# A change to a kernel

A Trainium2 kernel in raw Bass. Each change is traced through the code before it is run; then its result is given, and at the end why.

## The inputs

The reference program's inputs, by name, type and shape:

~~~text
x: float32 [8, 256, 256]
ctx_1024: float32 [8, 256, 256]
mask_1x1xSxS2_ik0: int32 [1, 1, 256, 256]
L0_attn_Wq: float32 [256, 256]
L0_attn_bq: float32 [256]
L0_attn_Wk: float32 [256, 256]
L0_attn_bk: float32 [256]
L0_attn_Wv: float32 [256, 256]
L0_attn_bv: float32 [256]
L0_attn_Wo: float32 [256, 256]
L0_attn_bo: float32 [256]
L0_xattn_Wv: float32 [256, 256]
L0_xattn_bv: float32 [256]
L0_xattn_Wk: float32 [256, 256]
L0_xattn_bk: float32 [256]
L0_xattn_Wq: float32 [256, 256]
L0_xattn_bq: float32 [256]
L0_xattn_Wo: float32 [256, 256]
L0_xattn_bo: float32 [256]
L0_ffn_Wg: float32 [256, 8]
L0_ffn_W1: float32 [8, 256, 1024]
L0_ffn_b1: float32 [8, 1024]
L0_ffn_W2: float32 [8, 1024, 256]
L0_ffn_b2: float32 [8, 256]
~~~

## The kernel

This version passes the check below. Parts that the changes do not touch are left out, as marked.

~~~python
from contextlib import ExitStack
from functools import partial
import concourse.bass as bass
from concourse import mybir
F32 = mybir.dt.float32
F32R = mybir.dt.float32r
BF16 = mybir.dt.bfloat16
I32 = mybir.dt.int32
U32 = mybir.dt.uint32
ALU = mybir.AluOpType
ACT = mybir.ActivationFunctionType
AX = mybir.AxisListType
P = 128
NB = 8
S = 256
# ... lines 16 to 40 left out
class Step:
# ... lines 42 to 48 left out
    def inside(self, count):
        return not isinstance(self.v, int) or 0 <= self.v < count
LAST_BATCH = Step((NB - 1) // 2, (NB - 1) % 2)
def pipeline(eng, count, lag, body, first):
    for n in range(first):
        body(Step(n // 2, n % 2))
    pairs = (count - first) // 2
# ... lines 56 to 58 left out
    for n in range(first + 2 * pairs, count + lag):
        body(Step(n // 2, n % 2))
def wait_count(eng, sem, count, apart):
    if apart is not None and not isinstance(count, int):
        register, passed = apart
        eng.reg_mov(register, count)
        count = eng.snap(register)
        eng.wait_ge(passed, 16)
    eng.wait_ge(sem, count)
# ... lines 68 to 72 left out
    def wait(self, eng, step, k=None, apart=None):
# ... lines 74 to 82 left out
    def wait(self, eng, step, apart=None):
# ... lines 84 to 96 left out
def sem(core, name):
    return core.ctx.enter_context(core.nc.semaphore(name))
def event(core, name, per=1):
    return Event(sem(core, name), per)
def dma_event(core, name, per=1):
    return ParityDma([sem(core, f"{name}{i}") for i in range(2)], per)
def run(core):
    nc, t = core.nc, core.t
    core.psum = [core.ctx.enter_context(nc.psum_tensor(f"bank{i}", [P, 512], F32)) for i in range(8)]
    top = nc.sbuf_usable_end
    core.base = (nc.sbuf_base + 63) // 64 * 64
    core.cursor = core.base
    core.top = top
# ... lines 110 to 119 left out
    for name, (engine, setup, finish) in programs.items():
        @engine
        def _(eng, name=name, setup=setup, finish=finish):
# ... lines 123 to 129 left out
def buffer(core, name, free, dt=F32, parts=P):
# ... lines 131 to 149 left out
    core.cursor = place(NE - 3)
    plan_even_stacks(core)
    assert core.cursor <= place(NE - EARLY)
    core.cursor = places
    plan_odd_stacks(core)
    assert core.cursor <= place(NE - 3)
    core.cursor = zone
    plan_late_experts(core, late_end)
    assert core.cursor <= places
    core.cursor = places
    core.experts_w = buffer(core, "experts_w", [NE * PLACE])
def plan_shared(core):
    sb = partial(buffer, core)
    core.ident = sb("ident", [P])
    core.ones = sb("ones", [P])
    core.x2 = sb("x2", [TT, D])
    core.logits = sb("logits", [TT, NE])
    core.gate_w = sb("gate_w", [KT, NE])
    core.top8 = sb("top8", [TT, 8])
    core.idx8 = sb("idx8", [TT, 8], U32)
    core.tile_expert = sb("tile_expert", [MAX_TILES + 1], I32)
    core.tile_loads = sb("tile_loads", [MAX_TILES + 1], I32)
    core.tile_col = sb("tile_col", [MAX_TILES + 1], I32)
    core.stats = sb("stats", [3, KT, 6])
    core.moments = sb("moments", [3, KT, 2])
    core.rstd = sb("rstd", [3, KT])
    core.minus_half = sb("minus_half", [KT])
    core.neg_ksq = sb("neg_ksq", [KT])
    core.r_den = sb("r_den", [KT])
    core.bias_col = {k: sb("bias_" + "_".join(k), [KT])
# ... lines 180 to 182 left out
    core.w = {}
    core.tr_hi, core.tr_lo = [None] * 3, [None] * 3
    core.tr_hi[2], core.tr_lo[2] = sb("tr_hi2", [KT, S], F32R), sb("tr_lo2", [KT, S], F32R)
    core.w["xattn", "Wo"] = (sb("xattnWoh", [KT, D], F32R), sb("xattnWol", [KT, D], F32R))
    core.xn_ffn = sb("xn_ffn", [KT, D])
    core.xf_t = sb("xf_t", [KT, S])
def plan_early(core):
    sb = partial(buffer, core)
    core.neg_half = sb("neg_half", [P])
    for i in range(2):
        core.tr_hi[i], core.tr_lo[i] = sb(f"tr_hi{i}", [KT, S], F32R), sb(f"tr_lo{i}", [KT, S], F32R)
    for n in ("q", "p"):
        core.hi[n], core.lo[n] = sb(n + "_hi", [KT, S], F32R), sb(n + "_lo", [KT, S], F32R)
# ... lines 196 to 199 left out
    core.bias_row = {k: sb("bias_" + "_".join(k), [D])
# ... lines 201 to 203 left out
    core.q_stack, core.k_stack, core.v_aug = ([sb(f"{n}0", shape, dt), None] for n, shape, dt in (
        ("q_stack", [KT, H // KT, S], F32R), ("k_stack", [H // KT, S], F32R), ("v_aug", [KT, H, 32], F32)))
    core.hi["k"], core.lo["k"] = sb("k_hi", [KT, S], F32R), sb("k_lo", [KT, S], F32R)
def plan_odd_stacks(core):
    sb = partial(buffer, core)
    core.q_stack[1] = sb("q_stack1", [KT, H // KT, S], F32R)
    core.k_stack[1] = sb("k_stack1", [H // KT, S], F32R)
    core.v_aug[1] = sb("v_aug1", [KT, H, 32])
    core.exp_ring = sb("exp_ring", [8, 2, S])
    core.heads_t = sb("heads_t", [4, S])
    core.heads = sb("heads", [KT, D])
    core.value_bias = core.heads[:, 0, :].rearrange("p (m n) -> p m n", m=KT)
    core.ident_bf = sb("ident_bf", [P], BF16)
    core.mask_q = sb("mask_q", [KT, S], BF16)
    core.mask_k = sb("mask_k", [KT, S], BF16)
    core.max_hi = sb("max_hi", [S], F32R)
    core.max_lo = sb("max_lo", [S], F32R)
    core.one_rows = core.max_hi[0:1, :]
    core.row_max = sb("row_max", [KT, H])
    core.r_heads = sb("r_heads", [KT, H])
    for n in ("cq", "ck"):
        core.hi[n], core.lo[n] = sb(n + "_hi", [KT, S], F32R), sb(n + "_lo", [KT, S], F32R)
    core.ctx_in = sb("ctx_in", [KT, D])
    core.xn = sb("xn", [KT, D])
    core.xn_cross = sb("xn_cross", [KT, D])
    core.x1 = sb("x1", [KT, D])
    core.full = sb("full", [KT, S])
    core.mask_int = core.full[:, :, :].bitcast(I32)
    core.q_sq, core.k_sq = sb("q_sq", [KT, S]), sb("k_sq", [KT, S])
    core.prob = sb("prob", [KT, S])
def plan_late_experts(core, late_end):
    sb = partial(buffer, core)
    core.hid_t = [sb(f"hid_t{i}", [FT, P]) for i in range(2)]
    core.y = [sb(f"y{i}", [D]) for i in range(2)]
    start = core.cursor
    row_hot, tile_vals = sb("row_hot", [count(1), P], F32R), sb("tile_vals", [count(1), 3, *col_shape(1)], F32R)
    end, core.cursor = core.cursor, start
    core.filler = sb("filler", [2, NE // 2, P])
    assert core.cursor <= end
    core.cursor = start + KT * S * 4
    assert core.cursor == late_end
    core.b1_rows = sb("b1_rows", [P])
    core.cursor = end
    core.b1_cols = sb("b1_cols", [NE * FT])
    core.b2_row = sb("b2_row", [NE * D])
    core.slots_in = [sb(f"slots_in{i}", [D]) for i in range(2)]
    core.slots_t = [sb(f"slots_t{i}", [KT, P]) for i in range(2)]
    core.b1_tile = [sb(f"b1_tile{i}", [FT]) for i in range(2)]
    core.gather_now = [sb(f"gather_now{i}", [1], U32) for i in range(2)]
    core.scatter_now = [sb(f"scatter_now{i}", [1], U32) for i in range(2)]
    core.iota_f = sb("iota_f", [P])
    core.iota_p = sb("iota_p", [TT], I32)
    core.token_f = sb("token_f", [TT])
    core.strict = sb("strict", [P])
    core.choice = sb("choice", [TT, 2])
    core.onehot = sb("onehot", [2, TT, NE])
    core.both = sb("both", [TT, NE])
    start = core.cursor
    core.totals = sb("totals", [TT, NE])
    core.within = sb("within", [TT, NE])
    core.running = [sb(f"running{i}", [TT, NE]) for i in range(2)]
    end, core.cursor = core.cursor, start
    core.cmp_tiles = sb("cmp_tiles", [LAST, NE - 1])
    core.jumps = sb("jumps", [LAST, NE - 1])
    assert core.cursor <= end
    core.cursor = start
    core.tmp = sb("tmp", [3, COLS[1] + 1])
    assert core.cursor <= end
    core.cursor = start
    core.iota_i = sb("iota_i", [P], I32)
    core.cursor = end
    core.rank = sb("rank", [TT, NE])
    core.picked = sb("picked", [2, TT, NE])
    core.slot = sb("slot", [2, TT])
    core.slot_int, core.tile_int, core.row_int = (sb(n, [2, TT], I32) for n in ("slot_int", "tile_int", "row_int"))
    core.slot_tile = sb("slot_tile", [2, TT])
    core.slot_row = sb("slot_row", [2, TT])
    core.first_count = sb("first_count", [NE])
    core.cmp_count = sb("cmp_count", [NE, 16])
    core.own_tiles = sb("own_tiles", [NE])
    core.tiles_of = [sb(f"tiles_of{i}", [NE]) for i in range(2)]
    core.taken_to = sb("taken_to", [NE])
    core.taken = sb("taken", [NE])
    core.jump = sb("jump", [NE])
    core.expert_f = sb("expert_f", [LAST])
    core.loads_f = sb("loads_f", [LAST])
    core.col_f = sb("col_f", [LAST])
    core.delta = sb("delta", [TT])
# ... lines 292 to 295 left out
    core.local_hot = [sb(f"local_hot{g}", [count(g), LOCAL[g]]) for g in range(2)]
    core.local_vals = [sb(f"local_vals{g}", [3, count(g), LOCAL[g]]) for g in range(2)]
# ... lines 298 to 308 left out
    core.row_hot = ([sb(f"row_hot{i}", [count(0), P], F32R) for i in range(2)], [row_hot])
    core.tile_vals = ([sb(f"tile_vals{i}", [count(0), 3, *col_shape(0)], F32R) for i in range(2)], [tile_vals])
    assert core.cursor <= end
    core.cursor = end
def count(g):
# ... lines 314 to 355 left out
def setup_sync(core, e):
# ... lines 357 to 360 left out
    for i, (m, n) in enumerate(WEIGHTS):
        loads(core, e, raw_weight(core, i), t[f"L0_{m}_{n}"].rearrange("(k p) n -> p k n", p=P),
                   E[("weights", "weights_value", "weights_cross", "weights_last")[i // 2]])
def setup_constants(core, e):
# ... lines 365 to 367 left out
    for (m, n), dst in core.bias_row.items():
        row = t[f"L0_{m}_{n}"].rearrange("(a n) -> a n", a=1)
        loads(core, e, dst[:, :], row.partition_broadcast(P), sem)
    loads(core, e, core.gate_w[:, :, :], t["L0_ffn_Wg"].rearrange("(k p) n -> p k n", p=P), sem)
def bias_columns(core, e, key, sem):
    (m, n), dst = key, core.bias_col[key]
    with core.nc.allow_non_contiguous_dma("256 bias values, one per partition"):
        for k in range(KT):
            if m == "xattn":
                col = core.t[f"L0_{m}_{n}"].rearrange("(i c d o) -> c d i o", c=KT, d=HD, o=1)[k]
            else:
                col = core.t[f"L0_{m}_{n}"][k * P:(k + 1) * P].rearrange("(p o) -> p o", o=1)
# ... lines 380 to 393 left out
def setup_scalar(core, e):
# ... lines 395 to 400 left out
    e.activation(core.mask_k[:, :, :], core.psum[7][:, :], ACT.Copy).then_inc(E["masks_ready"], 1)
def setup_gpsimd(core, e):
# ... lines 403 to 411 left out
    e.tensor_copy(core.ident_bf[:, :], core.ident[:, :]).then_inc(pool, 1)
# ... lines 413 to 429 left out
                        .to_broadcast([1, H // KT, S])).then_inc(E["prior_pool"], 16)
    for p in range(2):
        e.memset(core.q_stack[p][:, :, :, :].bitcast(F32), 0.0).then_inc(E["stacks_zero"], 1)
def setup_vector(core, e):
    E = core.E
    e.wait_ge(E["mask_in"], 16)
    e.tensor_scalar(core.mask_q[:, :, :], core.mask_int, 0.0, MASKED, ALU.is_equal, ALU.mult)\
        .then_inc(E["neg_mask"], 1)
def setup_tensor(core, e):
    E = core.E
    e.wait_ge(E["const_pool"], 11)
    e.wait_ge(E["neg_mask"], 1)
    for kt in range(KT):
        for qt in range(KT):
            mm = e.matmul(core.psum[7][:, kt * S + qt * P:kt * S + (qt + 1) * P],
                          core.mask_q[:, qt, kt * P:(kt + 1) * P], core.ident_bf[:, :], start=True, stop=True)
    mm.then_inc(E["neg_mask"], 1)
def split_weights(core, name, e, first, count, loads_sem, loads_count):
    E, pieces = core.E, weight_pieces(core)
    if name == "scalar":
        e.wait_ge(E[loads_sem], loads_count)
    for i in range(first, first + count):
        raw, hi, lo = pieces[i]
        if name == "scalar":
            e.activation(hi, raw, ACT.Copy).then_inc(E["weights_split"], 1)
        elif name == "vector":
            e.wait_ge(E["weights_split"], i + 1)
            e.tensor_tensor(lo, raw, hi.bitcast(F32), ALU.subtract).then_inc(E["const_vec"], 1)
    if name == "tensor" and first == 0:
        e.wait_ge(E["const_vec"], count)
def setup_over(core, e):
    E = core.E
    e.wait_ge(E["prior_pool"], 64)
    e.wait_ge(E["value_ones"], 2)
    e.wait_ge(E["consts_in"], 16 * 10)
def combine_values(core, name, e, part):
    E = core.E
    raw_v, raw_o = (raw_weight(core, WEIGHTS.index(("attn", n))) for n in ("Wv", "Wo"))
    value_t = core.heads_t[:, 0:KT, :]
    hi, lo = core.w["attn", "Wvo"]
    if name == "tensor":
        if part == 0:
            e.wait_ge(E["weights_value"], 32)
            e.wait_ge(E["masks_ready"], 1)
            for m in range(KT):
                for k in range(KT):
                    mm = e.transpose(core.psum[7][:, m * D + k * P:m * D + (k + 1) * P],
                                     raw_v[:, k, m * P:(m + 1) * P], core.ident[:, :])
            mm.then_inc(E["value_t"], 1)
        elif part == 1:
            e.wait_ge(E["value_t_copied"], 1)
            for k in range(KT):
                for m in range(KT):
                    mm = e.matmul(core.psum[3][:, k * D:(k + 1) * D], value_t[:, m, k * P:(k + 1) * P],
                                  raw_o[:, m, :], start=m == 0, stop=m == KT - 1)
            mm.then_inc(E["value_product"], 1)
        else:
            e.wait_ge(E["value_bias"], KT)
            for m in range(KT):
                mm = e.matmul(core.psum[4][:, 0:D], core.value_bias[:, m, :], raw_o[:, m, :],
                              start=m == 0, stop=m == KT - 1)
            mm.then_inc(E["bias_product"], 1)
            e.wait_ge(E["value_lo"], 1)
    elif name == "scalar":
        if part == 0:
            e.wait_ge(E["value_t"], 1)
            e.activation(value_t, core.psum[7][:, :], ACT.Copy).then_inc(E["value_t_copied"], 1)
        elif part == 1:
            e.wait_ge(E["value_product"], 1)
            e.activation(hi[:, :, :], core.psum[3][:, :], ACT.Copy).then_inc(E["value_hi"], 1)
    elif name == "vector":
        if part == 1:
            e.wait_ge(E["value_hi"], 1)
            e.tensor_tensor(lo[:, :, :], core.psum[3][:, :], hi[:, :, :].bitcast(F32), ALU.subtract)\
                .then_inc(E["value_lo"], 1)
            e.wait_ge(E["consts_in"], 16 * 10)
            for m in range(KT):
                e.tensor_scalar(core.value_bias[:, m, :], core.ones[:, :], core.bias_col["attn", "bv"][:, m:m + 1],
                                None, ALU.mult).then_inc(E["value_bias"], 1)
        elif part == 2:
# ... lines 510 to 518 stand in the diff
    if name != "gpsimd":
        at(-1, st_normalise, 0)
    split_weights(core, name, eng, 0, 2, "weights", 16 * 2)
    at(-1, st_transpose, "xnT")
    combine_values(core, name, eng, 0)
    split_weights(core, name, eng, 2, 4, "weights_cross", 16 * 2)
    if name == "scalar":
        eng.wait_ge(core.E["consts_first"], 16 * 4)
    at(-1, st_project, "k")
    at(-1, st_project, "q")
    combine_values(core, name, eng, 1)
    at(-1, st_key_norms)
# ... lines 531 to 536 stand in the diff
def attention(core, name, eng, it):
    def at(lag, fn, *args):
        b = it.back(lag)
        if b.inside(NB):
            fn(core, name, eng, b, it, *args)
    def scores(lag, *tiles):
        for n in tiles:
            at(lag, st_scores, n)
    def exps(lag, *tiles):
        for n in tiles:
            at(lag, st_exps, n)
    if name == "sync":
        if it.v == 1:
            for x in range(EARLY):
                load_expert(core, eng, x, core.E["experts_in"])
        if it.v >= 0:
            at(0, st_project, "ck")
            at(0, st_project, "cq")
        at(-1, st_normalise, 0)
        if it.v == -1:
            setup_constants(core, eng)
            core.e["p_q"].wait(eng, it.back(-1))
            rows = core.t["x"].rearrange("b (t p) d -> p (b t) d", p=P)
            loads(core, eng, core.x2[:, 2 * KT:, :], rows[:, 2 * KT:, :], core.E["x_rest"])
        at(3, st_output)
        at(3, st_normalise, 2)
        at(1, st_maxima)
        if it.v == NB:
            experts_sync(core, eng)
        elif it.v == NB + 1:
            experts_rest_sync(core, eng)
        return
    choosing, placing = it.v == NB, it.v == NB + 1
    if it.v == -1:
        first_iteration(core, name, eng, it)
        return
    if it.v > 0:
        at(0, st_rbf)
    elif name in ("tensor", "scalar"):
        setup_over(core, eng)
    at(-1, st_moments, 0)
    scores(1, 3)
    at(3, st_output)
    exps(2, 0, 1)
    at(0, st_rbf_split)
    at(3, st_moments, 2)
    if choosing and name == "gpsimd":
        routing_gpsimd(core, eng)
    if choosing and name == "vector":
        memory_over(core, eng)
        routing_choice(core, eng, 0)
    if placing and name == "vector":
# ... lines 589 to 594 stand in the diff
        table_product(core, eng, 0, 0)
    at(2, st_weighted, 0)
    exps(2, 7)
    at(0, st_moments, 1)
    exps(2, 8, 9)
    at(0, st_normalise, 1)
    exps(2, 10)
    if choosing and name == "tensor":
        prefix_product(core, eng, 0)
    if placing and name == "tensor":
# ... lines 605 to 610 stand in the diff
    at(2, st_weighted, 1)
    exps(2, 12)
    if placing and name == "tensor":
        table_product(core, eng, 0, 2)
    at(-1, st_normalise, 0)
    exps(2, 13, 14, 15)
    at(3, st_normalise, 2)
    if choosing and name == "scalar":
        routing_exp(core, eng, 0)
    if choosing and name == "vector":
        routing_counts(core, eng, 0)
        first_tiles(core, eng)
    if placing and name == "tensor":
        table_product(core, eng, 0, 3)
        b1_transpose(core, eng)
    if placing and name == "vector":
        routing_table(core, eng, 0, 2)
# ... lines 628 to 635 stand in the diff
    at(-1, st_project, "k")
    scores(1, 10, 11)
    at(-1, st_project, "q")
    at(-1, st_value)
    at(-1, st_key_norms)
    at(2, st_weighted, 3)
    scores(1, 12, 13)
    at(3, st_router_transpose)
# ... lines 644 to 649 stand in the diff
    scores(0, 0, 1, 2)
    if choosing and name == "vector":
        routing_slots(core, eng, 0)
        routing_table(core, eng, 0, 0)
def bank_free(eng, b, *readers):
    for event, back, k in readers:
        if b.back(back).inside(NB):
            event.wait(eng, b.back(back), k)
            return
def st_moments(core, name, eng, b, it, n):
    stats, eps_done, rstd_done, done = (core.e[f"ln{n}{x}"] for x in ("_stats", "_eps", "_rstd", ""))
    if name == "vector":
        src = core.x1[:, :, :] if n == 1 else x2_of(core, b)
        if n == 0:
            if isinstance(b.v, int) and b.v < 2:
                eng.wait_ge(core.E[f"x_first{b.v}"], 16)
            else:
                eng.wait_ge(core.E["x_rest"], 16)
        elif n == 1:
            core.e["x1"].wait(eng, b, apart=core.apart)
        else:
            core.e["x2"].wait(eng, b, apart=core.apart)
        for t in range(KT):
            stats.at(eng.bn_stats(core.stats[:, n, t, :], src[:, t, :]))
        for t in range(KT):
            stats.wait(eng, b, t, apart=core.apart)
            stats.at(eng.bn_aggr(core.moments[:, n, t, :], core.stats[:, n, t, :]))
    elif name == "gpsimd":
        stats.wait(eng, b, apart=core.apart)
        eps_done.at(eng.tensor_scalar(core.rstd[:, n, :], core.moments[:, n, :, 1], EPS, None, ALU.add))
        eps_done.wait(eng, b)
        rstd_done.at(eng.tensor_tensor(core.rstd[:, n, :], core.rstd[:, n, :], core.minus_half[:, :], ALU.pow))
def st_normalise(core, name, eng, b, it, n):
    rstd_done, done = core.e[f"ln{n}_rstd"], core.e[f"ln{n}"]
    if name == "vector":
        src = core.x1[:, :, :] if n == 1 else x2_of(core, b)
        dst = (core.xn, core.xn_cross, core.xn_ffn)[n]
        rstd_done.wait(eng, b)
        if n == 0:
            core.e["p_xnT"].wait(eng, b.back(1))
        elif n == 1:
            core.e["p_xcT"].wait(eng, b.back(1))
        else:
            core.e["p_xfT"].wait(eng, b.back(1))
            core.xn_stored.wait(eng, b.back(1))
        for t in range(KT):
            done.at(eng.tensor_scalar(dst[:, t, :], src[:, t, :], core.moments[:, n, t, 0:1],
                                      core.rstd[:, n, t:t + 1], ALU.subtract, ALU.mult))
    elif name == "gpsimd" and n == 0:
        bias = core.bias_row["attn", "bo"][:, :].rearrange("p (o n) -> p o n", o=1).to_broadcast([P, KT, D])
        done.wait(eng, b)
        if isinstance(b.v, int) and b.v == 0:
            eng.wait_ge(core.E["output_bias"], 1)
        core.e["xb"].at(eng.tensor_tensor(x2_of(core, b), x2_of(core, b), bias, ALU.add))
    elif name == "sync" and n == 0:
        core.e["p_ctxT"].wait(eng, b.back(1), apart=core.apart)
        rows = core.t["ctx_1024"].rearrange("b (t p) d -> b p t d", p=P)
        core.ctx_loaded.at(eng.dma_start(core.ctx_in[:, :, :], rows[b.v]), b)
    elif name == "sync" and n == 2:
        store_normalised(core, eng, b)
def store_normalised(core, eng, b):
    core.e["ln2"].wait(eng, b, apart=core.apart)
    rows = core.xn_dram.rearrange("(b t p) d -> b p t d", p=P, t=KT)
    core.xn_stored.at(eng.dma_start(rows[b.v], core.xn_ffn[:, :, :]), b)
def st_transpose(core, name, eng, b, it, which):
    src, bank, res = {
        "xnT": (core.xn, 2, 0), "hT": (core.heads, 2, 2),
        "ctxT": (core.ctx_in, 2, 1), "xcT": (core.xn_cross, 1, 0),
    }[which]
    done, hi, lo = (core.e[x] for x in (f"p_{which}", f"{which}_hi", f"{which}_lo"))
    ps = core.psum[bank]
    if name == "tensor":
        if which == "xnT":
            bank_free(eng, b, (core.e["ctxT_lo"], 1, 0))
        elif which == "hT":
            bank_free(eng, b, (core.e["gate"], 1, 0), (core.e["v_split"], -3, 0))
        elif which == "ctxT":
            bank_free(eng, b, (core.e["hT_lo"], 3, 0), (core.e["v_split"], 0, 0))
        elif which == "xcT":
            core.e["x1"].wait(eng, b, 0)
# ... lines 730 to 761 left out
def split_product(eng, out, left, right, skip=False, start=True, stop=True):
    terms = [(lh, rh) for (lh, _), (rh, _) in zip(left, right)]
    terms += [(lh, rl) for (lh, _), (_, rl) in zip(left, right)]
    terms += [(ll, rh) for (_, ll), (rh, _) in zip(left, right)]
# ... lines 766 to 769 left out
def st_project(core, name, eng, b, it, which):
# ... lines 771 to 778 left out
    ps = core.psum[bank]
# ... lines 780 to 842 left out
def st_value(core, name, eng, b, it):
    ps = core.psum[2]
# ... lines 845 to 862 left out
def st_key_norms(core, name, eng, b, it):
    ps = core.psum[1]
# ... lines 865 to 876 left out
def st_rbf(core, name, eng, b, it):
    ps = core.psum[0]
# ... lines 879 to 909 left out
def st_rbf_out(core, name, eng, b, it):
    banks = (core.psum[1], core.psum[0])
# ... lines 912 to 937 left out
def st_cross_value(core, name, eng, b, it):
    ps = core.psum[1]
# ... lines 940 to 957 left out
def st_scores(core, name, eng, b, it, n):
    q_stack, k_stack = core.q_stack[b.p], core.k_stack[b.p]
    i, c = n // 2, n % 2
    ps = core.psum[3 + n % 4]
    if name == "tensor":
# ... lines 963 to 971 left out
        eng.matmul(ps[:, :], core.ident_bf[:, :], core.mask_q[:, :, :], start=True, stop=False,
# ... lines 973 to 984 left out
def st_maxima(core, name, eng, b, it):
    ps = core.psum[0]
# ... lines 987 to 1009 left out
def st_exps(core, name, eng, b, it, n):
    rows = QROWS + 2
    i, c = n // 2, n % 2
    ps = core.psum[3 + n % 4]
    if name == "tensor":
# ... lines 1015 to 1022 left out
        eng.matmul(ps[:, :], core.ident_bf[:, :], core.mask_k[:, :, :], start=True, stop=False,
# ... lines 1024 to 1037 left out
def st_weighted(core, name, eng, b, it, g):
    ps = core.psum[7]
# ... lines 1040 to 1059 left out
def st_heads_transposed(core, name, eng, b, it):
    for qt in range(KT):
        ps = core.psum[qt]
# ... lines 1063 to 1086 left out
def st_output(core, name, eng, b, it):
    ps = core.psum[1]
# ... lines 1089 to 1109 left out
def st_router_transpose(core, name, eng, b, it):
    ps = core.psum[2]
# ... lines 1112 to 1123 left out
def st_router(core, name, eng, b, it):
    ps = core.psum[2]
# ... lines 1126 to 1181 left out
def prefix_banks(core, g):
    ps = core.psum[(0, 7)[g]]
# ... lines 1184 to 1193 left out
def table_product(core, e, g, c):
# ... lines 1195 to 1198 left out
    for tt in range(count(g)):
        mm = e.matmul(core.psum[(0, 7)[g]][:, 0:3 * COLS[g]], core.row_hot[g][buf][:, tt, :],
                      core.tile_vals[g][buf][:, tt, :, :, :].rearrange("p a e t -> p (a e t)"),
                      start=c == 0 and tt == 0, stop=c == 3 and tt == count(g) - 1)
    mm.then_inc(r["table"], 1)
def b1_transpose(core, e):
    r, n = core.r, NE * FT
    e.wait_ge(r["b1_in"], 16 * NE)
    e.transpose(core.psum[0][:, 2 * P:2 * P + n], core.b1_rows[0:n, :], core.ident[0:n, 0:n]).then_inc(r["b1_t"], 1)
# ... lines 1208 to 1293 left out
def filler_product(core, e, half):
    e.wait_ge(core.r["counted"], 2)
    e.wait_ge(core.r["filler"], half + 1)
    for x in range(NE // 2):
        col = 3 * P + half * NE // 2 + x
        for tt in range(2):
            mm = e.matmul(core.psum[7][:, col:col + 1], core.filler[:, tt, x, :], core.token_f[:, tt:tt + 1],
                          start=tt == 0, stop=tt == 1)
    mm.then_inc(core.r["filled"], 1)
def filler_columns(core, e):
    e.wait_ge(core.r["filled"], 2)
    link(core, e.tensor_copy(core.first_ids[:, :], core.psum[7][:, 3 * P:3 * P + NE]))
# ... lines 1306 to 1379 left out
def routing_table(core, e, g, c):
    r, j, n, width = core.r, c // 2, count(g), LOCAL[g]
# ... lines 1382 to 1404 left out
def routing_index(core, e, g):
# ... lines 1406 to 1410 left out
    ps = core.psum[(0, 7)[g]][:, 0:3 * COLS[g]].rearrange("p (a c) -> p a c", a=3)
    link(core, e.tensor_copy(core.table[g][:, :, 0:COLS[g]], ps))
    if g == 0:
        link(core, e.tensor_copy(core.b1_cols[:, :], core.psum[0][:, 2 * P:2 * P + NE * FT]))
# ... lines 1415 to 1539 left out
def ex_rows_t(core, name, eng, b):
    ps = core.psum[0]
# ... lines 1542 to 1559 left out
def ex_hidden(core, name, eng, b):
    half_tiles = FT // 2
    banks = [core.psum[3 + 2 * b.p + half] for half in range(2)]
# ... lines 1563 to 1591 left out
def ex_out(core, name, eng, b):
    ps = core.psum[1 + b.p]
# ... lines 1594 to 1628 left out
INPUTS = ["x", "ctx_1024", "mask_1x1xSxS2_ik0"] + [
    f"L0_{m}_{n}" for m in ("attn", "xattn") for n in ("Wq", "bq", "Wk", "bk", "Wv", "bv", "Wo", "bo")] + [
# ... lines 1631 to 1643 left out
~~~

## The check

Each version is built for the chip and then run in the instruction-level simulator with its race detector on. The run must end, and the outputs must be finite and agree with the reference within bounds. A version can fail by a data race, a semaphore race, a deadlock, NaN or inf, wrong values, a read of memory that it has not written, or a refusal by the build. The simulator fills memory that was never written with NaN and refuses most reads of bytes that still belong to an earlier tile.

## Change 1, to the kernel above

~~~diff
--- before.py
+++ after.py
@@ -510,9 +510,14 @@
             e.wait_ge(E["bias_product"], 1)
             row = core.bias_row["attn", "bo"]
             e.tensor_tensor(row[:, :], core.psum[4][:, 0:D], row[:, :], ALU.add).then_inc(E["output_bias"], 1)
+def keep_going(core, name, eng, count):
+    if name == "tensor":
+        for _ in range(count):
+            eng.matmul(core.psum[6][:, :], core.ident_bf[:, :], core.mask_q[:, :, :], start=True, stop=True)
 def first_iteration(core, name, eng, it):
     def at(lag, fn, *args):
         fn(core, name, eng, it.back(lag), it, *args)
+    keep_going(core, name, eng, 7)
     at(-1, st_moments, 0)
     if name == "gpsimd":
         setup_stacks(core, eng)
@@ -531,6 +536,7 @@
     at(-1, st_rbf)
     combine_values(core, name, eng, 2)
     at(-1, st_value)
+    keep_going(core, name, eng, 4)
     split_weights(core, name, eng, 6, 2, "weights_last", 16 * 2)
     if name == "gpsimd":
         at(-1, st_normalise, 0)
@@ -589,6 +595,8 @@
         routing_table(core, eng, 0, 1)
     at(0, st_transpose, "ctxT")
     exps(2, 2, 3, 4)
+    if it.v in (0, 1):
+        keep_going(core, name, eng, 5)
     at(0, st_rbf_out)
     exps(2, 5, 6)
     if placing and name == "tensor":
@@ -605,6 +613,8 @@
         table_product(core, eng, 0, 1)
     if it.v == 0 and name == "tensor":
         eng.wait_ge(core.E["const_vec"], len(weight_pieces(core)))
+    if it.v in (0, 1):
+        keep_going(core, name, eng, 2)
     at(0, st_project, "ck")
     exps(2, 11)
     at(0, st_transpose, "xcT")
@@ -628,8 +638,12 @@
         routing_table(core, eng, 0, 3)
         routing_index(core, eng, 0)
     scores(1, 4, 5)
+    if it.v == 0:
+        keep_going(core, name, eng, 4)
     at(0, st_project, "cq")
     at(-1, st_transpose, "xnT")
+    if it.v == 0:
+        keep_going(core, name, eng, 4)
     scores(1, 6)
     at(2, st_weighted, 2)
     scores(1, 7, 8, 9)
@@ -644,6 +658,8 @@
     at(2, st_heads_transposed)
     scores(1, 14, 15)
     at(3, st_router)
+    if it.v == 0:
+        keep_going(core, name, eng, 3)
     at(0, st_cross_value)
     at(1, st_maxima)
     at(2, st_transpose, "hT")
~~~

### Trace

1. The diff, hunk by hunk.
- Hunk 1: adds `keep_going`, which on `tensor` issues `count` matmuls into `core.psum[6][:, :]` from `ident_bf` and `mask_q`, `start=True, stop=True`, with no wait and no increment. It calls it with 7 at the head of `first_iteration` (`it.v == -1`).
- Hunk 2: 4 more in `first_iteration`, after `st_value`.
- Hunk 3: 5 after `exps(2, 2, 3, 4)` for `it.v` 0 and 1.
- Hunk 4: 2 before `st_project "ck"` for `it.v` 0 and 1.
- Hunk 5: for `it.v == 0`, 4 after `scores(1, 4, 5)` and 4 before `scores(1, 6)`.
- Hunk 6: 3 after `st_router` for `it.v == 0`, which is after `scores(1, 14, 15)`.
No buffer, semaphore or wait is added or removed.

2. Legality of the new matmul. The output is bank 6, `[P, 512]` F32, one whole bank, written by TensorE. `ident_bf` is `[P]` BF16 per partition; `mask_q` is `[KT, S]` BF16. `setup_scalar` copies `core.psum[7][:, :]` (512 columns) into `mask_k` of `[KT, S]`, so KT·S = 512 and KT = 2. The Trainium skill, "PSUM — Partial Sum Buffer", allows one matmul at most 512 fp32 output columns; 512 fits. The operands equal those of `eng.matmul(ps[:, :], core.ident_bf[:, :], core.mask_q[:, :, :], start=True, stop=False,` in `st_scores`. That call carries further arguments on a line left out, so whether the builder needs one of them for a bank rewritten without a read is not printed. No space is taken.

3. Are the inputs written before the first read? `mask_q` is written in `setup_vector` with `.then_inc(E["neg_mask"], 1)`, and `setup_tensor` has `e.wait_ge(E["neg_mask"], 1)`. `ident_bf` is written in `setup_gpsimd` with `.then_inc(pool, 1)`, and `setup_tensor` has `e.wait_ge(E["const_pool"], 11)` before its own matmul reads `core.ident_bf[:, :]`. The binding of `pool` and the count to 11 are left out. Both waits stand on the tensor queue ahead of every new matmul, which closes the first read. Both buffers are in `plan_odd_stacks` and are read later by `st_scores`, `ident_bf` by `st_exps` too; the new reads end at `it.v == 1`, well before `experts_sync` at `it.v == NB`.

4. Loop form. `attention` already evaluates `it.v == 1`, `it.v >= 0` and `it.v > 0` as Python conditions, so `it.v in (0, 1)` makes the same kind of comparison. `pipeline` traces its first trips with integer steps through `for n in range(first)`; the value of `first` is left out. The existing `if it.v == 1:` expert load needs trip 1 traced as an integer step too. Nothing new arises here.

5. Who else uses bank 6? The printed users are `core.psum[3 + n % 4]` in `st_scores` and `st_exps`, which gives bank 6 for n = 3, 7, 11, 15, and `ex_hidden` with `3 + 2 * b.p + half`, in the expert phase. `combine_values` uses banks 7, 3 and 4. The bank table of `st_project` is left out. Printed stages outside the score ring use banks 0, 1, 2 and 7.

6. Trip `it.v == -1`. The printed calls of `first_iteration` hold no `scores` or `exps`. The 7 and the 4 matmuls meet no printed reader of bank 6.

7. Which batch does a lag name? `Step.back` is left out, so it is derived from use. `core.e["p_xnT"].wait(eng, b.back(1))` guards the overwrite of `xn` against the previous batch, so `back(lag)` is v − lag. In `first_iteration`, `it.back(-1)` gives batch 0, and `st_normalise` tests `b.v == 0`, which agrees. `at` runs a stage only if 0 ≤ v − lag < 8.

8. Trip `it.v == 0`, run by hand. Lag 1 gives batch −1, lag 2 gives −2, lag 3 gives −3: every `scores(1, …)`, `exps(2, …)` and `st_weighted` is skipped. Hunks 3, 4, 5 and 6 issue 5 + 2 + 4 + 4 + 3 = 18 matmuls into bank 6. The only score tiles are the closing `scores(0, 0, 1, 2)`: banks 3, 4, 5 for batch 0. Bank 6 has only TensorE writers in this trip. Hunk 5's position before `scores(1, 6)` and hunk 6's after `scores(1, 14, 15)` would clash with live tiles in later trips, but the guard `it.v == 0` keeps them out.

9. Trip `it.v == 1`, run by hand. Lag 1 gives batch 0, lag 2 gives −1. The order on the tensor queue is: `st_rbf` (batch 1), `scores(1, 3)` (batch 0, n = 3, bank 3 + 3 % 4 = 6), `st_output` skipped, `exps(2, 0, 1)` skipped, `st_rbf_split`, `st_transpose "ctxT"` (batch 1), `exps(2, 2, 3, 4)` skipped, then `keep_going(…, 5)` into bank 6. Tile 3 must be read out of bank 6 by a non-tensor engine; `row_max` of `[KT, H]` and `st_maxima` point to a row maximum, but the reader's lines are left out. Question: is that read ordered before the five new writes?

10. `keep_going` has no wait, so only a wait already on the tensor queue between `scores(1, 3)` and hunk 3 can order it. On trips 2 to 8 the next writer of bank 6 is `exps(2, 3)`, whose waits (left out) would free the bank. At `it.v == 1` that call is skipped for batch −1, so its waits are absent. What remains is `st_rbf_split` and the `ctxT` transpose.

11. The `ctxT` waits. `bank_free(eng, b, (core.e["hT_lo"], 3, 0), (core.e["v_split"], 0, 0))` with b = 1: back 3 is −2, outside, so the wait is on `v_split` of batch 1. `at(-1, st_value)` produced that in trip 0, before `scores(1, 3)` was issued, so it says nothing about tile 3's reader. A wait on `ctx_loaded` concerns a DMA. The rest of `st_transpose` is left out.

12. `st_rbf_split` is left out, including whether it has a tensor branch. It would close the gap only if TensorE waited there on an increment made after the reader of tile 3 completed. No printed line does that. A `_split` event elsewhere names scalar and vector work (`weights_split`), and the consumer that follows, `at(0, st_rbf_out)`, stands after hunk 3, so a wait there comes too late for the five writes.

13. What the unordered pair does. The Trainium skill, "PSUM — Partial Sum Buffer", states that a TensorE write and a ScalarE or VectorE read on one bank × quadrant collide, and that matmuls complete in program order. That order covers only the tensor writes among themselves. The new matmul overwrites all 512 columns on 128 partitions with `mask_q` alone, while tile 3's scores of batch 0 may still be unread. This is a write-after-read on bank 6 with no printed semaphore between the two engines.

14. Hunk 4 at `it.v == 1`. Before it stand `st_rbf_out` and, on the vector side, `st_moments 1` and `st_normalise 1`. A tensor wait in `st_rbf_out` may order these two writes after tile 3's reader; the lines are left out. The next score tile in bank 6 is n = 7, issued later on the same queue with `start=True`, and matmul order puts it after them. From trip 2 on no new matmul is issued.

15. Weighing. Operands, first reads and trips −1 and 0 close on printed lines. No semaphore count changes, so neither a semaphore race nor a deadlock follows. One access stays open: the five writes of hunk 3 at `it.v == 1` against the read of `scores(1, 3)` in bank 6. The missing order is structural and stands on every schedule, unless a left-out tensor wait in `st_rbf_split` or `st_transpose` supplies it. Wrong row maxima for one tile would come later, and only on some timings. The forecast is that the race detector reports the conflict on bank 6 first.

Verdict before the run: it fails with a data race (chance of passing: 36 in 100).

### Result

The version failed with a data race.

~~~text
PsumBankConflict: PSUM bank conflict (core 0): DVE READ(bank6) and the earlier PE WRITE(bank6) both use PSUM bank 6, partitions 0-31, and nothing orders them: the earlier instruction is PE instruction #236 and engine DVE is only synchronized with PE instructions through #227.
Prior Instruction I-2957 :  PE Matmult out=[dt.float32@bank6_set:[[512, 128], [1, 512]]] in=[dt.bfloat16@mask_q_114_set:[[512, 128], [1, 512]], dt.bfloat16@ident_bf_113_set:[[128, 128], [1, 128]]] start_tensor_calc=True stop_tensor_calc=True tile_size=(128, 128) tile_position=(0, 0) 
Current Instruction I-7808 : DVE TensorReduce wait:S[e_s_tile]>=4 out=[dt.float32@row_max_118_set+9:[[32, 128], [16, 2]]] in=[dt.float32@bank6_set:[[512, 128], [256, 2], [1, 256]]] op=AluOpType.max axis=AxisListType.X  update:S[e_maxed]++1
~~~

## Trying a fix

Step 13 found it. The DVE read, tile 3 of batch 0 (`S[e_s_tile]>=4`, `row_max` offset 9), reaches only PE #227; PE write #236 is likely hunk 3's last. Hunk 4's pair shares the gap. Bank 7 avoids it: trip 1 skips `st_weighted`, and `value_t_copied` frees it.

~~~diff
--- before.py
+++ after.py
@@ -511,8 +511,8 @@
             row = core.bias_row["attn", "bo"]
             e.tensor_tensor(row[:, :], core.psum[4][:, 0:D], row[:, :], ALU.add).then_inc(E["output_bias"], 1)
-def keep_going(core, name, eng, count):
+def keep_going(core, name, eng, count, bank=6):
     if name == "tensor":
         for _ in range(count):
-            eng.matmul(core.psum[6][:, :], core.ident_bf[:, :], core.mask_q[:, :, :], start=True, stop=True)
+            eng.matmul(core.psum[bank][:, :], core.ident_bf[:, :], core.mask_q[:, :, :], start=True, stop=True)
 def first_iteration(core, name, eng, it):
     def at(lag, fn, *args):
@@ -597,5 +597,5 @@
     exps(2, 2, 3, 4)
     if it.v in (0, 1):
-        keep_going(core, name, eng, 5)
+        keep_going(core, name, eng, 5, (6, 7)[it.v])
     at(0, st_rbf_out)
     exps(2, 5, 6)
@@ -615,5 +615,5 @@
         eng.wait_ge(core.E["const_vec"], len(weight_pieces(core)))
     if it.v in (0, 1):
-        keep_going(core, name, eng, 2)
+        keep_going(core, name, eng, 2, (6, 7)[it.v])
     at(0, st_project, "ck")
     exps(2, 11)
~~~

In trip 1 all seven extra matmuls leave the score ring, so tile 3 survives for its reader. The tensor queue waited on `value_t_copied` after the last printed read of bank 7, and `st_weighted` first runs in trip 2 on the same queue. No count or space changes. The risk is a left-out stage, such as the bank table of `st_project`, that uses bank 7 in trips 0 or 1; the printed bank use makes that unlikely. Chance of passing: 85 in 100.

The patched version passed the check.

The run confirms that the checker accepts the seven matmuls of `it.v == 1` in bank 7; the patched version was not run on a chip. The patch cures the fault, adds no wait and gives up no matmul. That no left-out stage needs bank 7 then was a guess. "Hunk 4's pair shares the gap" is not shown: a left-out wait in `st_rbf_out` may order it, and that hunk was not run alone.

## Why change 1 failed

The Trainium skill, "PSUM — Partial Sum Buffer", gives the rule: two engines must not touch one bank × quadrant unordered. Before the change, the next printed tensor write to bank 6 after tile 3 at `it.v == 1` was that of `scores(1, 7, 8, 9)`; from `it.v == 2` on it is that of `exps(2, 2, 3, 4)`. Both likely stand behind left-out waits.

A chip can be harmed: an overlap raises `PSUM_COLLISION`, and an early write replaces the scores with the mask alone.

The trace in hindsight. The forecast was right. Steps 9 and 10 hold and decide the case. Steps 11 and 12 rested on left-out lines of `st_transpose` and `st_rbf_split`; the message settles that no tensor wait there orders the write after the read. It confirms step 9's guess of a row maximum, and it settles step 2: the build accepted the matmul. Step 14's doubt about the two later writes stays open.

To carry over. When wait-free filler matmuls are added to a software pipeline's first trips, run each trip by hand with its lags and check whether an active stage has already filled that PSUM bank for a reader on another engine, and whether a wait on the tensor queue orders the new write after that read. A stage skipped in those trips takes its bank-freeing waits with it.
